# A change to a kernel

A Trainium2 kernel in raw Bass. Each change is traced through the code before it is run; then its result is given, and at the end why.

## The kernel

This version passes the check below. Parts that the changes do not touch are left out, as marked.

~~~python
from contextlib import ExitStack
import concourse.bass as bass
from concourse import mybir
ALU = mybir.AluOpType
ACT = mybir.ActivationFunctionType
F32 = mybir.dt.float32
BF16 = mybir.dt.bfloat16
I32 = mybir.dt.int32
AX = mybir.AxisListType.X
P = 128
H = 48
A = 40
EM = 32
# ... lines 14 to 16 left out
E = 400000
NB = -(-N // P)
NP = NB * P
LAST = N - (NB - 1) * P
J = E // P
# ... lines 22 to 32 stand in the diff
WR = H + 4
FMAX = 3.4028234663852886e38
# ... lines 35 to 42 stand in the diff
    def __call__(self, ins):
# ... lines 44 to 49 stand in the diff
    def leave(self, turns):
        assert self.n == self.per_turn, self.n
        self.base, self.n = 0, self.before + turns * self.per_turn
def bc(ap, dim, n):
    shape = list(ap.shape)
    shape[dim] = n
    return ap.to_broadcast(shape)
# ... lines 57 to 60 left out
def load_resident(nc, c, sem):
    d, r = c.d, c.r
    s_w, s_res, s_edge, s_edge_free, s_fill, s_iota, s_const, s_v, s_pe = (
        sem(n) for n in ("weight_loaded", "resident_loaded", "edge_loaded", "edge_cleared", "fill", "iota", "const", "load_dve", "load_pe"))
    with (
        nc.sbuf_tensor("iota_i", [P, P], I32) as iota_i,
        nc.sbuf_tensor("iota_p", [P, 1], I32) as iota_p,
        nc.sbuf_tensor("fall_scratch", [P, J], BF16) as scratch,
        nc.sbuf_tensor("falls", [P, 1], F32) as falls,
        nc.psum_tensor("falls_ps", [P, 512], F32) as falls_ps,
        nc.Block() as block,
    ):
        @block.sync
        def _(sp):
            sp.dma_start(r.src[:, 0:J], d.src.rearrange("(p j) -> p j", p=P)).then_inc(s_edge, 16)
# ... lines 76 to 86 left out
        def _(act):
            act.wait_ge(s_fill, 2)
            act.dma_start(r.x[:, 0:NB - 1, :], nodes(d.x[0:(NB - 1) * P, :])).then_inc(s_res, 16)
            act.dma_start(r.x[0:LAST, NB - 1, :], d.x[(NB - 1) * P:N, :]).then_inc(s_res, 16)
            act.dma_start(r.mult[:, 0:NB - 1], d.node_vec[0:(NB - 1) * P].rearrange("(b p) -> p b", p=P)).then_inc(s_res, 16)
            act.dma_start(r.mult[0:LAST, NB - 1:NB], d.node_vec[(NB - 1) * P:N].rearrange("(p o) -> p o", o=1)).then_inc(s_res, 16)
            act.wait_ge(s_res, 64)
        @block.gpsimd
        def _(gp):
# ... lines 96 to 100 left out
            gp.affine_select(out=r.ident[:, :], in_=r.ident[:, :], compare_op=ALU.not_equal, fill=1.0, base=0,
                             pattern=[[-1, P]], channel_multiplier=1).then_inc(s_const, 1)
            gp.affine_select(out=r.before[:, :], in_=r.ones[:, :], compare_op=ALU.is_gt, fill=0.0, base=0,
                             pattern=[[1, P]], channel_multiplier=-1).then_inc(s_const, 1)
        @block.tensor
        def _(pe):
            pe.wait_ge(s_v, 5)
            pe.matmul(falls_ps[:, 0:1], lhsT=r.ones[:, :], rhs=falls[:, :], start=True, stop=True).then_inc(s_pe, 1)
# ... lines 109 to 124 left out
def first_segments(nc, c, sem):
    r = c.r
    s_v, s_pe = sem("first_dve"), sem("first_pe")
    with (
        nc.sbuf_tensor("len_scratch", [P, J], BF16) as scratch,
        nc.sbuf_tensor("small", [P, 8], F32) as small,
        nc.sbuf_tensor("diag", [P, P], F32) as diag,
        nc.psum_tensor("full_ps", [P, 512], F32) as full_ps,
# ... lines 133 to 155 left out
        def _(pe):
            pe.wait_ge(s_v, 5)
            pe.matmul(full_ps[0:H, 0:P], lhsT=r.ones[:, 0:H], rhs=diag[:, :], start=True, stop=True).then_inc(s_pe, 1)
def layernorm_relu(nc, v, step, act_sem, dve_ready, h, x, tmp, stat, relu=True):
# ... lines 160 to 175 left out
class NodeProduct:
    CB = 4
    TURNS = (NB // CB) // 2
    def __init__(self, nc, ctx, sem, name, rhs, width):
        self.rhs, self.width = rhs, width
        self.place = ctx.enter_context(nc.sbuf_tensor(name + "_h", [P, 2, self.CB, H], F32))
        self.hT = ctx.enter_context(nc.sbuf_tensor(name + "_hT", [H, 2, self.CB * P], F32))
        self.tp = [ctx.enter_context(nc.psum_tensor(f"{name}_tp{s}", [H, self.CB * P], F32)) for s in range(2)]
        self.banks = 1 if width <= P else 2
# ... lines 185 to 187 left out
        self.placed, self.turned, self.back, self.made, self.taken, self.pe_go = (
            sem(f"{name}_{n}") for n in ("placed", "turned", "back", "made", "taken", "pe_go"))
# ... lines 190 to 238 left out
        sb = lambda n, s, t=F32: ctx.enter_context(nc.sbuf_tensor(n, s, t))
# ... lines 240 to 242 left out
        bias = sb("bias0", [P, 2, H])
        emb, embT, adT, embs = sb("emb", [NZ, EM]), sb("embT", [EM, NZ]), sb("adaptT", [EM, EM]), sb("embs", [NZ, 2 * EM])
        zrow, zhot = sb("zrow", [NZ, 2, CW], I32), sb("zhot", [NZ, 2, CW])
        rows = sb("rows0", [P, NB, W0])
        zps = [ctx.enter_context(nc.psum_tensor(f"zps{k}", [P, 7, 2 * EM], F32)) for k in range(2)]
        ld, zld, v_s, ready, rt, hs, ps, zh, zm, zt, wr = (
            sem(n) for n in ("l0_weights", "l0_types", "l0_dve", "l0_var", "l0_root", "l0_h", "l0_small_pe", "l0_hot", "l0_hot_mm",
                             "l0_hot_taken", "l0_rows_written"))
        np0 = NodeProduct(nc, ctx, sem, "n0", wT[:, :], 2 * H)
        block = ctx.enter_context(nc.Block())
# ... lines 253 to 302 left out
        def _(act):
            root(nc, act, ready, 1, rt, stat)
            np0.on_scalar(act)
# ... lines 306 to 323 left out
def sort_by_dst(nc, c, sem):
    d, r = c.d, c.r
    GB = 25
    GN = J // GB
    assert GB * GN == J
    F = 8
    with ExitStack() as ctx:
        sb = lambda n, s, t=F32: ctx.enter_context(nc.sbuf_tensor("so_" + n, s, t))
        orig, key, mask, scan, pos = sb("orig", [P, J]), sb("key", [P, J], BF16), sb("mask", [P, J], BF16), sb("scan", [P, J]), sb("pos", [P, J])
        cnt, tot, start, here = (sb(n, [P, P]) for n in ("cnt", "tot", "start", "here"))
        rec, idx, before_first = sb("rec", [P, GB, F]), sb("idx", [P, GB], I32), sb("before_first", [P, 1])
        rows = sb("rows", [P, GB, A])
        scan_i = scan[:, :].bitcast(I32)
        ps = ctx.enter_context(nc.psum_tensor("so_ps", [P, 2, 256], F32))
        it, od = sem("so_iota"), sem("so_orig")
        with nc.Block() as block:
            @block.gpsimd
            def _(gp):
                gp.iota(scan_i, pattern=[[1, J]], base=0, channel_multiplier=J).then_inc(it, 1)
            @block.vector
            def _(v):
                v.wait_ge(it, 1)
                v.tensor_copy(orig[:, :], scan_i).then_inc(od, 1)
                v.wait_ge(od, 1)
            @block.scalar
            def _(act):
                act.wait_ge(od, 1)
            @block.tensor
            def _(pe):
                pe.wait_ge(od, 1)
            @block.sync
            def _(sp):
                sp.wait_ge(od, 1)
# ... lines 357 to 361 left out
                def _(pe):
                    pe.wait_ge(counted, 1)
                    pe.matmul(ps[:, 0, 0:P], lhsT=r.ones[:, :], rhs=cnt[:, :], start=True, stop=True)
                    pe.matmul(ps[:, 1, 0:P], lhsT=r.before[:, :], rhs=cnt[:, :], start=True, stop=True).then_inc(based, 1)
# ... lines 366 to 411 left out
                def _(gp):
                    with gp.Fori(0, GN) as i:
                        gp.wait_ge(ready, i + 1)
                        gp.sem_inc(go, 1)
                        for b in range(GB):
                            gp.indirect_dma_start(array, bass.IndirectOffsetOnAxis(ap=idx[:, b:b + 1], axis=0), rec[:, b, :], None).then_inc(moved, 16)
# ... lines 418 to 432 left out
                def _(v):
                    v.memset(before_first[:, :], -1.0).then_inc(cleared, 1)
                    for k, to in enumerate((r.src[:, 0:J], r.dst[:, 1:], r.gidx_i, r.w, orig[:, :])):
                        v.wait_ge(ld, 16 * (k + 1))
                        v.tensor_copy(to, pos[:, :]).then_inc(conv, 1)
                    v.wait_ge(ld, 96)
                    v.tensor_copy(r.dst[:, 0:1], before_first[:, :]).then_inc(conv, 1)
                    v.wait_ge(conv, 6)
        ready, gathered, stored, go = (sem("so_" + n) for n in ("attr_ready", "attr_gathered", "attr_stored", "attr_go"))
        with nc.Block() as block:
            @block.vector
            def _(v):
                with v.Fori(0, GN) as i:
                    v.tensor_scalar(idx[:, :], orig[:, bass.ds(i * GB, GB)], 0.0, None, ALU.add).then_inc(ready, 1)
                    v.wait_ge(stored, i * 16 + 16)
            @block.gpsimd
            def _(gp):
                with gp.Fori(0, GN) as i:
                    gp.wait_ge(ready, i + 1)
                    gp.sem_inc(go, 1)
                    for b in range(GB):
                        gp.indirect_dma_start(rows[:, b, :], None, d.attr, bass.IndirectOffsetOnAxis(ap=idx[:, b:b + 1], axis=0)).then_inc(gathered, 16)
            @block.sync
            def _(sp):
                attr_v = d.attr_sorted.rearrange("(p j) c -> p j c", p=P)
                with sp.Fori(0, GN) as i:
                    sp.wait_ge(gathered, i * (16 * GB) + 16 * GB)
                    sp.dma_start(attr_v[:, bass.ds(i * GB, GB), :], rows[:, :, :]).then_inc(stored, 16)
                sp.wait_ge(stored, 16 * GN)
def gather_reduce(nc, c, sem, name, table, width, state_dram, largest):
    d, r = c.d, c.r
    first = largest
    HB = B // 2
# ... lines 466 to 468 left out
    with ExitStack() as ctx:
        sb = lambda n, s, t=F32: ctx.enter_context(nc.sbuf_tensor(name + n, s, t))
        ring, idx, state, flag = sb("ring", [P, 2, B, width]), sb("idx", [P, 2, B], I32), sb("state", [P, 2, B, H]), sb("flag", [P, 2, B])
        gathered = [sem(f"{name}_gathered{s}") for s in range(2)]
        stored = [sem(f"{name}_state_stored{s}") for s in range(2)]
        kept = [sem(f"{name}_emb_stored{s}") for s in range(2)]
        idx_ready, pool_go, state_ready, emb_ready, dv = (sem(f"{name}_{n}") for n in ("idx_ready", "pool_go", "state_ready", "emb_ready", "dve"))
        if first:
            emb = sb("emb", [P, 2, B, EM])
            hot = sb("hot", [P, 2, HB, P + NB], BF16)
            dsti = sb("dsti", [P, 2, B], I32)
# ... lines 480 to 486 stand in the diff
            hot_ready, hot_used, counted, base_made, zeroed, zero_ready, pe_done = (
                sem(f"{name}_{n}") for n in ("hot_ready", "hot_used", "counted", "base_made", "zeroed", "zero_ready", "pe_done"))
        block = ctx.enter_context(nc.Block())
        @block.gpsimd
        def _(gp):
            def gather(s, nb):
                for b in range(nb):
                    gp.indirect_dma_start(ring[:, s, b, :], None, table,
                                          bass.IndirectOffsetOnAxis(ap=idx[:, s, b:b + 1], axis=0)).then_inc(gathered[s], 16)
            with gp.Fori(0, NI) as i:
                for s in range(2):
                    gp.wait_ge(idx_ready, i * 2 + (s + 1))
                    gp.sem_inc(pool_go, 1)
                    gather(s, B)
            gp.wait_ge(idx_ready, 2 * NI + 1)
            gather(0, TAIL)
        @block.sync
        def _(sp):
            state_v = state_dram[0:E, :].rearrange("(p j) c -> p j c", p=P)
            emb_v = d.emb_edge.rearrange("(p j) c -> p j c", p=P) if first else None
            for s in range(2):
                sp.sem_inc(stored[s], 16)
                if first:
                    sp.sem_inc(kept[s], 16)
            def store(g, s, nb):
                if first:
                    sp.wait_ge(emb_ready, g + 1)
                    sp.dma_start(emb_v[:, bass.ds(g * B, nb), :], emb[:, s, 0:nb, :]).then_inc(kept[s], 16)
                sp.wait_ge(state_ready, g + 1)
                sp.dma_start(state_v[:, bass.ds(g * B, nb), :], state[:, s, 0:nb, :]).then_inc(stored[s], 16)
# ... lines 517 to 520 left out
            for s in range(2):
                sp.wait_ge(stored[s], 16 * (NI + 2 - s))
                if first:
                    sp.wait_ge(kept[s], 16 * (NI + 2 - s))
        @block.vector
        def _(v):
# ... lines 527 to 529 left out
            def stage(g, s):
                v.tensor_scalar(idx[:, s, :], r.src[:, bass.ds(g * B, B)], 0.0, None, ALU.add).then_inc(idx_ready, 1)
            def reduce(i, s, nb):
                g = i * 2 + s
                if largest:
                    step(v.tensor_scalar(flag[:, s, 0:nb], r.same[:, bass.ds(g * B, nb)], 2.0, -1.0, ALU.mult, ALU.add))
# ... lines 536 to 563 stand in the diff
            for s in range(2):
                stage(s, s)
            if first:
                v.sem_inc(hot_used, 2)
# ... lines 568 to 571 left out
            def turn(i, extra):
                for s in range(2):
                    reduce(i, s, B)
                    if first:
# ... lines 576 to 582 stand in the diff
                    step.enter(i, 2 * (B + 1))
                    turn(i, None)
                step.leave(NI)
                reduce(NI, 0, TAIL)
            else:
# ... lines 588 to 592 left out
                def rank_block(i, s):
# ... lines 594 to 596 left out
                    step(v.scalar_tensor_tensor(scan[:, :], key[:, :], r.iota[:, bass.ds(b, 1)], scan[:, :], ALU.is_equal, ALU.mult))
                    step(v.tensor_tensor(r.pos, r.pos, scan[:, :], ALU.add))
                with v.Fori(0, TA) as i:
                    step.enter(i, 2 * (B + 4 + QB))
                    turn(i, count_blocks)
# ... lines 602 to 612 stand in the diff
                step(v.tensor_tensor(here[:, :], start[:, :], base_ps[:, 1, 0:P], ALU.add))
                step(v.memset(r.pos, 0.0))
                with v.Fori(TA, NI) as i:
                    step.enter(i - TA, 2 * (B + 4 + 4))
# ... lines 617 to 623 stand in the diff
                step(v.tensor_scalar(keyi, r.pos_i, P - 1, None, ALU.bitwise_and))
                step(v.tensor_scalar(r.pos_i, r.pos_i, 7, None, ALU.arith_shift_right))
                step(v.scalar_tensor_tensor(r.pos_i, keyi, float(XR), r.pos_i, ALU.mult, ALU.add))
        if first:
            @block.scalar
            def _(act):
                def keep(i, s, nb):
                    act.wait_ge(gathered[s], (i + 1) * (16 * B) if nb == B else NI * 16 * B + 16 * nb)
                    act.wait_ge(kept[s], i * 16 + 16)
                    act.activation(emb[:, s, 0:nb, :], ring[:, s, 0:nb, H:], ACT.Copy).then_inc(emb_ready, 1)
                act.wait_ge(zero_ready, 2)
# ... lines 635 to 642 stand in the diff
                act.wait_ge(zeroed, 64 * NI)
            @block.tensor
            def _(pe):
                pe.wait_ge(zero_ready, 2)
                pe.matmul(cnt_ps[:, 0:NB], lhsT=zb[:, :], rhs=zb[:, 0:NB], start=True, stop=False, skip_group_check=True)
                def columns(i, s, half, nb):
                    pe.wait_ge(hot_ready, i * 4 + (2 * s + half + 1))
                    for b in range(nb):
                        last = pe.matmul(cnt_ps[:, 0:NB], lhsT=hot[:, half, b, 0:P], rhs=hot[:, half, b, P:], start=False, stop=False,
                                         skip_group_check=True)
                    last.then_inc(hot_used, 1)
# ... lines 654 to 661 left out
                pe.matmul(base_ps[:, 1, 0:P], lhsT=r.before[:, :], rhs=cnt[:, :], start=True, stop=True).then_inc(base_made, 1)
# ... lines 663 to 665 left out
def mend_and_take(nc, c, sem, name, state_dram, largest, ends, out):
    d, r = c.d, c.r
    with ExitStack() as ctx:
        sb = lambda n, s, t=F32: ctx.enter_context(nc.sbuf_tensor(name + n, s, t))
        last, lastT, flagT, carry, carried, row = (sb("last", [P, H]), sb("lastT", [H, P]), sb("flagT", [H, P]), sb("carry", [H, P + 1]),
# ... lines 671 to 673 left out
        ld, rd, dv, pt, mended, taken, started, stored = (sem(f"{name}_{n}") for n in ("last", "row", "dve", "pe", "mended", "taken", "started", "stored"))
        block = ctx.enter_context(nc.Block())
        @block.sync
        def _(sp):
            sp.dma_start(last[:, :], state_dram[0:E, :].rearrange("(p j) c -> p j c", p=P)[:, J - 1, :]).then_inc(ld, 16)
            sp.wait_ge(ld, 16)
        @block.tensor
        def _(pe):
            pe.wait_ge(ld, 16)
            pe.transpose(tps[0:H, 0:P], last[:, :], r.ident[:, :]).then_inc(pt, 1)
            pe.wait_ge(started, 1)
            pe.transpose(t2s[:, 0:H], carry[:, 0:P], r.ident[0:H, 0:H]).then_inc(pt, 1)
# ... lines 686 to 705 left out
        def _(gp):
            gp.indirect_dma_start(row[:, :], None, state_dram, bass.IndirectOffsetOnAxis(ap=r.mend_read[:, :], axis=0)).then_inc(rd, 16)
            gp.wait_ge(mended, 1)
            gp.indirect_dma_start(state_dram, bass.IndirectOffsetOnAxis(ap=r.mend_write[:, :], axis=0), row[:, :], None).then_inc(stored, 16)
            gp.wait_ge(stored, 16)
            for b in range(NB):
                gp.indirect_dma_start(out[:, b, :], None, state_dram, bass.IndirectOffsetOnAxis(ap=ends[:, b:b + 1], axis=0)).then_inc(taken, 16)
            gp.wait_ge(taken, 16 * NB)
def rows_of_dst(nc, c, sem):
    r = c.r
    with (
        nc.sbuf_tensor("rd_a", [P, 5, NB], F32) as w,
        nc.sbuf_tensor("rd_node", [P, NB], I32) as node,
# ... lines 719 to 721 left out
        pt, dv, it = sem("rd_pe"), sem("rd_dve"), sem("rd_iota")
        @block.gpsimd
        def _(gp):
            gp.iota(node[:, :], pattern=[[P, NB]], base=E, channel_multiplier=1).then_inc(it, 1)
        @block.tensor
        def _(pe):
            pe.matmul(ps[:, 0, 0:NB], lhsT=r.before[:, :], rhs=r.deg[:, :], start=True, stop=True)
            pe.matmul(ps[:, 1, 0:NB], lhsT=r.ones[:, :], rhs=r.deg[:, :], start=True, stop=True).then_inc(pt, 1)
# ... lines 730 to 749 left out
        rows = ctx.enter_context(nc.sbuf_tensor("rows1", [P, NB, WX], F32))
        block = ctx.enter_context(nc.Block())
        dv, ready, rt, rows_ready, wr, angle, sine = (sem("f0_" + n) for n in ("dve", "var", "root", "rows", "written", "angle", "sine"))
# ... lines 753 to 773 left out
        def _(act):
            root(nc, act, ready, 1, rt, stat)
            act.wait_ge(angle, 1)
            act.activation(r.cut, r.cut, ACT.Sin).then_inc(sine, 1)
        @block.sync
        def _(sp):
            sp.wait_ge(rows_ready, 1)
            sp.dma_start(nodes(d.rows1), rows[:, :, :]).then_inc(wr, 16)
            sp.wait_ge(wr, 16)
        @block.gpsimd
        def _(gp):
            gp.wait_ge(rows_ready, 1)
            sc = sem("f0_scattered")
            for b in range(NB):
                gp.indirect_dma_start(d.spread, bass.IndirectOffsetOnAxis(ap=r.starts[:, b:b + 1], axis=0), rows[:, b, :], None).then_inc(sc, 16)
            gp.wait_ge(sc, 16 * NB)
# ... lines 790 to 794 left out
        def _(sp):
            sp.dma_start(nodes(d.out[0:(NB - 1) * P, :]), r.x[:, 0:NB - 1, :]).then_inc(done, 16)
            sp.dma_start(d.out[(NB - 1) * P:N, :], r.x[0:LAST, NB - 1, :]).then_inc(done, 16)
            sp.wait_ge(done, 32)
def layer1_edges(nc, c, sem):
# ... lines 800 to 802 left out
    with ExitStack() as ctx:
        sb = lambda n, s, t=F32: ctx.enter_context(nc.sbuf_tensor("e1" + n, s, t))
        spread, attr, emb = sb("spread", [P, 2, B, WX]), sb("attr", [P, 2, B, A]), sb("emb", [P, 2, B, EM])
        row = sb("row", [P, 2, B, WX])
        same = sb("same", [P, 2, B])
# ... lines 808 to 811 left out
        ps = lambda n: [ctx.enter_context(nc.psum_tensor(f"e1{n}{s}", [P, 512], F32)) for s in range(2)]
# ... lines 813 to 818 left out
        block = ctx.enter_context(nc.Block())
# ... lines 820 to 915 left out
        def _(v):
# ... lines 917 to 924 left out
            def group(i, s, nb, first=False):
                g = i * 2 + s
                cols = bass.ds(g * B, nb)
                step(v.tensor_scalar(same[:, s, 0:nb], r.same[:, cols], 1.0, None, ALU.mult))
                v.wait_ge(spread_in[s], i * 16 + 16)
                for b in range(nb):
                    prev = row[:, s, b - 1, :] if b else row[:, 1 - s, B - 1, :]
# ... lines 932 to 946 left out
                for k in range(-(-nb // SB)):
# ... lines 948 to 950 left out
                    ins = v.tensor_tensor(gate[:, 0:n, :], gp_ps[q][:, 0:n * H].rearrange("p (b f) -> p b f", f=H),
# ... lines 952 to 959 left out
            with v.Fori(1, NI) as i:
                step.enter(i - 1, 2 * (1 + B + 3 + 6 + 3 * KB))
                for s in range(2):
                    group(i, s, B)
            step.leave(NI - 1)
# ... lines 965 to 975 stand in the diff
        nc.Block() as block,
    ):
# ... lines 978 to 984 stand in the diff
            for k in range(r.offset.shape[1] // W):
                pe.wait_ge(dv, 2 if k < 2 else k + 1)
                pe.matmul(cnt[0:1, k % 2, 0:W], lhsT=r.ones[0:NB, 0:1], rhs=ge[0:NB, k * W:(k + 1) * W], start=True, stop=True).then_inc(pt, 1)
        @block.vector
        def _(v):
            step = Steps(v, dv)
            v.wait_ge(pt, 1)
            step(v.tensor_copy(first[:, :], ft[:, 0:P]))
            v.wait_ge(it, 1)
            step(v.tensor_scalar(ge[:, :], tile[:, :], first[:, 0:1], None, ALU.is_ge))
# ... lines 995 to 1116 stand in the diff
        block = ctx.enter_context(nc.Block())
        @block.sync
        def _(sp):
            sp.dma_start(vec[:, 0, :], bcast_row(d.gamma)).then_inc(ld, 16)
            sp.dma_start(vec[:, 1, :], bcast_row(d.beta)).then_inc(ld, 16)
            sp.dma_start(w[:, :], d.W_2).then_inc(ld, 16)
            sp.wait_ge(ld, 48)
            sp.wait_ge(done, 1)
            sp.dma_start(nodes(d.rows2), r.a[:, :, :]).then_inc(wr, 16)
            sp.wait_ge(wr, 16)
# ... lines 1127 to 1132 stand in the diff
            step(v.tensor_tensor(r.a[:, :, :], r.a[:, :, :], y[:, :, :], ALU.add))
            layernorm_relu(nc, v, step, (rt, 1), ready, y[:, :, :], r.a[:, :, :], tmp, stat, relu=False)
            v.wait_ge(ld, 48)
            step(v.tensor_tensor(y[:, :, :], y[:, :, :], bc(vec[:, 0:1, :], 1, NB), ALU.mult))
# ... lines 1137 to 1148 left out
        def _(act):
            for k in range(3):
                root(nc, act, ready, k + 1, rt, stat)
            prod.on_scalar(act)
        @block.tensor
        def _(pe):
            pe.wait_ge(ld, 48)
            prod.on_tensor(pe, r.ident)
def layer2_finish(nc, c, sem):
    d, r = c.d, c.r
    with ExitStack() as ctx:
        sb = lambda n, s, t=F32: ctx.enter_context(nc.sbuf_tensor("f2" + n, s, t))
# ... lines 1161 to 1164 left out
        ld, dv, ready, rt = (sem("f2_" + n) for n in ("w_in", "dve", "var", "root"))
        wr = [sem(f"f2_written{s}") for s in range(2)]
        prod = NodeProduct(nc, ctx, sem, "n3", w[:, :], NR * H)
        block = ctx.enter_context(nc.Block())
# ... lines 1169 to 1183 left out
        def _(v):
# ... lines 1185 to 1194 left out
            def take(g, s, nb, rows):
                v.wait_ge(wr[s], (g - s) * 8 + 16)
                for k, part in enumerate(rows):
                    n = part.shape[1]
                    last = v.tensor_copy(y[:, s, k * prod.per:k * prod.per + n, :], part)
# ... lines 1200 to 1202 left out
        def _(act):
            root(nc, act, ready, 1, rt, stat)
            prod.on_scalar(act)
        @block.tensor
        def _(pe):
            pe.wait_ge(ld, 32)
            prod.on_tensor(pe, r.ident)
def layer3_finish(nc, c, sem, acc):
    d, r = c.d, c.r
    ld, dv = sem("f3_b_in"), sem("f3_dve")
    with nc.sbuf_tensor("f3b", [P, 1, H], F32) as b, nc.Block() as block:
        @block.sync
        def _(sp):
            sp.dma_start(b[:, 0, :], bcast_row(d.b_3)).then_inc(ld, 16)
            sp.wait_ge(ld, 16)
        @block.vector
        def _(v):
            step = Steps(v, dv)
            step(v.tensor_tensor(r.x[:, :, :], r.x[:, :, :], acc[:, :, 0:H], ALU.add))
            v.wait_ge(ld, 16)
            step(v.tensor_tensor(r.x[:, :, :], r.x[:, :, :], bc(b[:, :, :], 1, NB), ALU.add))
def gnn(nc, x, src, dst, edge_attr_40, edge_type_4, edge_weight, node_type_119, node_vec, theta_w, theta_b, phi_w, phi_b,
# ... lines 1225 to 1227 left out
    d.x, d.src, d.dst, d.attr, d.edge_type, d.edge_weight, d.node_type, d.node_vec = (
        x, src, dst, edge_attr_40, edge_type_4, edge_weight, node_type_119, node_vec)
    d.theta_w, d.theta_b, d.phi_w, d.phi_b, d.emb, d.adaptW = theta_w, theta_b, phi_w, phi_b, emb, adaptW
    d.W1, d.b1, d.W2, d.b2, d.gamma, d.beta, d.W_2, d.b_2, d.W_3, d.b_3, d.out = W1, b1, W2, b2, gamma, beta, W_2, b_2, W_3, b_3, out
    def dram(name, shape):
        return nc.dram_tensor(name, shape, F32, kind="Internal").ap()
    d.rows0 = dram("rows0_dram", (NP, W0))
# ... lines 1235 to 1241 stand in the diff
    d.rows3 = dram("rows3_dram", (NP * NR, H))
    d.attr_sorted = dram("attr_sorted_dram", (E, A))
    d.sorted_records = [dram(f"sorted{k}_dram", (E, 8)) for k in range(2)]
    with ExitStack() as ctx:
        ctx.enter_context(nc.allow_non_contiguous_dma("small loads, one value at a time"))
        used = []
        def sem(name):
            used.append(nc.alloc_semaphore(name=name))
            return used[-1]
        def renew_semaphores():
            nc.clear_and_free_semaphores(used)
            nc.all_engine_barrier()
# ... lines 1254 to 1264 stand in the diff
        r.mend_read, r.mend_write, r.first_dst = res("mend_read", [P, 1], I32), res("mend_write", [P, 1], I32), res("first_dst", [P, 1], I32)
# ... lines 1266 to 1272 stand in the diff
            sort_by_dst(nc, c, sem)
        renew_semaphores()
        first_segments(nc, c, sem)
        layer0_tables(nc, c, sem)
        gather_reduce(nc, c, sem, "g0", d.rows0, W0, d.state, True)
        rows_of_dst(nc, c, sem)
        layer0_finish(nc, c, sem)
# ... lines 1280 to 1288 stand in the diff
            return store_x(nc, c, sem)
        renew_semaphores()
        gather_reduce(nc, c, sem, "g2", d.rows2, H, d.state2, False)
        layer2_finish(nc, c, sem)
# ... lines 1293 to 1299 stand in the diff
        'L0_gnn_theta_b', 'L0_gnn_phi_w', 'L0_gnn_phi_b', 'L1_gnn_W1', 'L1_gnn_b1', 'L1_gnn_W2', 'L1_gnn_b2', 'L1_gnn_emb',
        'L1_gnn_adaptW', 'L1_gnn_gamma', 'L1_gnn_beta', 'L2_gnn_W', 'L2_gnn_b', 'L3_gnn_W', 'L3_gnn_b']
# ... lines 1302 to 1320 left out
~~~

## The check

Each version is built for the chip and then run in the instruction-level simulator with its race detector on. The run must end, and the outputs must be finite and agree with the reference within bounds. A version can fail by a data race, a semaphore race, a deadlock, NaN or inf, wrong values, a read of memory that it has not written, or a refusal by the build. The simulator fills memory that was never written with NaN and refuses most reads of bytes that still belong to an earlier tile.

## Change 1, to the kernel above

~~~diff
--- before.py
+++ after.py
@@ -22,11 +22,11 @@
 B = 24
 NI = J // (2 * B)
 TAIL = J - 2 * NI * B
-T = 3224
+T = 3328
 BT = 26
 NT = T // (2 * BT)
-XR = 3250
-ZR = XR // NI
+SR = 3250
+XR = 3380
 TP = T + 2 * BT
 W0 = H + EM
 WX = H + 1 + EM
@@ -35,8 +35,8 @@
 EPS = 1e-5
 PI = 3.141592653589793
 JP = J + 2 * B
-assert J * P == E and 2 * NI * B + TAIL == J and T >= J + NB and 2 * NT * BT == T
-assert ZR * NI == XR and XR >= T and XR * P >= E + NP
+assert J * P == E and 2 * NI * B + TAIL == J and T >= J + 2 * NB and 2 * NT * BT == T
+assert SR % (2 * NI) == XR % (2 * NI) == 0 and XR >= T and SR * P >= E + NP
 class Steps:
     def __init__(self, eng, sem):
         self.eng, self.sem, self.n, self.base = eng, sem, 0, 0
@@ -44,6 +44,9 @@
         ins.then_inc(self.sem, 1)
         self.n += 1
         self.eng.wait_ge(self.sem, self.base + self.n)
+    def wait_last(self, behind=0):
+        self.n += 1
+        self.eng.wait_ge(self.sem, self.base + (self.n - behind))
     def enter(self, i, per_turn):
         self.before, self.per_turn = self.n, per_turn
         self.base, self.n = i * per_turn + self.before, 0
@@ -480,7 +483,7 @@
             key, mask, scan = sb("key", [P, J], BF16), sb("mask", [P, J], BF16), sb("scan", [P, J])
             keyi = scan[:, :].bitcast(I32)
             cnt, tot, tiles_i, start, here = sb("cnt", [P, P]), sb("tot", [P, P]), sb("tiles_i", [P, P], I32), sb("start", [P, P]), sb("here", [P, P])
-            zero = sb("zero", [P, ZR // 2 * WX])
+            zero = sb("zero", [P, SR // (2 * NI) * WX])
             zb = sb("zb", [P, P], BF16)
             cnt_ps = ctx.enter_context(nc.psum_tensor(name + "cnt_ps", [P, 512], F32))
             base_ps = ctx.enter_context(nc.psum_tensor(name + "base_ps", [P, 2, 256], F32))
@@ -536,28 +539,24 @@
                     step(v.tensor_scalar(flag[:, s, 0:nb], flag[:, s, 0:nb], FMAX, None, ALU.mult))
                 else:
                     step(v.tensor_scalar(flag[:, s, 0:nb], r.same[:, bass.ds(g * B, nb)], 1.0, None, ALU.mult))
+                if first:
+                    for q, (op, val) in enumerate(((ALU.arith_shift_right, 7), (ALU.bitwise_and, P - 1))):
+                        step(v.tensor_scalar(dsti[:, q, 0:nb], r.dst[:, bass.ds(g * B + 1, nb)], val, None, op))
                 v.wait_ge(gathered[s], (i + 1) * (16 * B) if nb == B else NI * 16 * B + 16 * nb)
                 v.wait_ge(stored[s], i * 16 + 16)
                 for b in range(nb):
                     prev = state[:, s, b - 1, :] if b else state[:, 1 - s, B - 1, :]
-                    ins = v.scalar_tensor_tensor(state[:, s, b, :], prev, flag[:, s, b:b + 1], ring[:, s, b, 0:H], op0, op1)
-                    step(ins)
+                    v.scalar_tensor_tensor(state[:, s, b, :], prev, flag[:, s, b:b + 1], ring[:, s, b, 0:H], op0, op1).then_inc(dv, 1)
+                    if first:
+                        half, k = divmod(b, HB)
+                        if k == 0:
+                            v.wait_ge(hot_used, i * 4 + (2 * s + half + 1))
+                        v.tensor_scalar(hot[:, half, k, 0:P], r.iota16[:, :], dsti[:, 1, b:b + 1], None, ALU.is_equal)
+                        hot_last = v.tensor_scalar(hot[:, half, k, P:], r.iota16[:, 0:NB], dsti[:, 0, b:b + 1], None, ALU.is_equal)
+                        if k == HB - 1 or b == nb - 1:
+                            hot_last.then_inc(hot_ready, 1)
+                    step.wait_last()
                 v.sem_inc(state_ready, 1)
-            def onehots(i, s, nb, half, n_after):
-                g = i * 2 + s
-                v.wait_ge(hot_used, i * 4 + (2 * s + half + 1))
-                for b in range(half * HB, min(nb, (half + 1) * HB)):
-                    v.tensor_scalar(hot[:, half, b - half * HB, 0:P], r.iota16[:, :], dsti[:, 1, b:b + 1], None, ALU.is_equal)
-                    v_last = v.tensor_scalar(hot[:, half, b - half * HB, P:], r.iota16[:, 0:NB], dsti[:, 0, b:b + 1], None, ALU.is_equal)
-                    yield_last = v_last
-                yield_last.then_inc(hot_ready, 1)
-            def count(i, s, nb):
-                g = i * 2 + s
-                for q, (op, val) in enumerate(((ALU.arith_shift_right, 7), (ALU.bitwise_and, P - 1))):
-                    step(v.tensor_scalar(dsti[:, q, 0:nb], r.dst[:, bass.ds(g * B + 1, nb)], val, None, op))
-                onehots(i, s, nb, 0, None)
-                if nb > HB:
-                    onehots(i, s, nb, 1, None)
             step(v.memset(state[:, 1, B - 1, :], neutral))
             if first:
                 v.memset(zero[:, :], 0.0).then_inc(zero_ready, 1)
@@ -576,7 +575,6 @@
                         v.wait_ge(emb_ready, i * 2 + (s + 1))
                     stage((i + 1) * 2 + s, s)
                     if first:
-                        count(i, s, B)
                         extra(i, s)
             if not first:
                 with v.Fori(0, NI) as i:
@@ -602,11 +600,11 @@
                 step.leave(TA)
                 v.sem_inc(counted, 1)
                 v.wait_ge(base_made, 1)
-                step(v.tensor_scalar(tot[:, :], base_ps[:, 0, 0:P], float(P - 1), None, ALU.add))
+                step(v.tensor_scalar(tot[:, :], base_ps[:, 0, 0:P], float(2 * P - 1), None, ALU.add))
                 step(v.tensor_copy(tiles_i[:, :], tot[:, :]))
-                step(v.tensor_scalar(tiles_i[:, :], tiles_i[:, :], 7, None, ALU.arith_shift_right))
+                step(v.tensor_scalar(tiles_i[:, :], tiles_i[:, :], 8, None, ALU.arith_shift_right))
                 step(v.tensor_copy(tot[:, :], tiles_i[:, :]))
-                step(v.tensor_scalar(tot[:, :], tot[:, :], 1.0, None, ALU.max))
+                step(v.tensor_scalar(tot[:, :], tot[:, :], 1.0, 2.0, ALU.max, ALU.mult))
                 step(v.tensor_tensor_scan(start[:, :], tot[:, :], tot[:, :], 0.0, ALU.add, ALU.bypass))
                 step(v.tensor_tensor(r.first_tile[:, :], start[:, :], tot[:, :], ALU.subtract))
                 step(v.tensor_scalar(start[:, :], r.first_tile[:, :], float(P), -1.0, ALU.mult, ALU.add))
@@ -617,7 +615,6 @@
                     turn(i, rank_block)
                 step.leave(NI - TA)
                 reduce(NI, 0, TAIL)
-                count(NI, 0, TAIL)
                 v.wait_ge(pe_done, 1)
                 step(v.tensor_copy(r.deg[:, :], cnt_ps[:, 0:NB]))
                 step(v.tensor_copy(r.pos_i, r.pos))
@@ -635,8 +632,8 @@
                 with act.Fori(0, NI) as i:
                     for s in range(2):
                         keep(i, s, B)
-                        for array, width in ((d.spread, WX), (d.records, WR)):
-                            part = ZR // 2 * width
+                        for array, rows, width in ((d.spread, SR, WX), (d.records, XR, WR)):
+                            part = rows // (2 * NI) * width
                             act.dma_start(array.rearrange("(p j) c -> p (j c)", p=P)[:, bass.ds((i * 2 + s) * part, part)],
                                           zero[:, 0:part]).then_inc(zeroed, 16)
                 keep(NI, 0, TAIL)
@@ -965,11 +962,11 @@
             group(NI, 0, TAIL)
 def tile_blocks(nc, c, sem):
     r = c.r
-    W = 496
+    W = 512
     assert r.offset.shape[1] % W == 0
     with (
-        nc.sbuf_tensor("tb_tile", [P, T // 13 * 16], I32) as tile,
-        nc.sbuf_tensor("tb_ge", [P, T // 13 * 16], F32) as ge,
+        nc.sbuf_tensor("tb_tile", [P, T // BT * 16], I32) as tile,
+        nc.sbuf_tensor("tb_ge", [P, T // BT * 16], F32) as ge,
         nc.sbuf_tensor("tb_first", [P, P], F32) as first,
         nc.psum_tensor("tb_ft", [P, 512], F32) as ft,
         nc.psum_tensor("tb_n", [P, 2, 512], F32) as cnt,
@@ -978,7 +975,7 @@
         it, pt, dv = sem("tb_iota"), sem("tb_pe"), sem("tb_dve")
         @block.gpsimd
         def _(gp):
-            gp.iota(tile[:, :], pattern=[[13, T // 13], [1, 16]], base=0, channel_multiplier=0).then_inc(it, 1)
+            gp.iota(tile[:, :], pattern=[[BT, T // BT], [2, 16]], base=0, channel_multiplier=0).then_inc(it, 1)
         @block.tensor
         def _(pe):
             pe.transpose(ft[:, 0:P], r.first_tile[:, :], r.ident[:, :]).then_inc(pt, 1)
@@ -995,122 +992,149 @@
             for k in range(r.offset.shape[1] // W):
                 v.wait_ge(pt, k + 2)
                 step(v.tensor_scalar(r.offset[0:1, k * W:(k + 1) * W], cnt[0:1, k % 2, 0:W], -1.0, float(H + 1), ALU.add, ALU.mult))
-def load_offsets(nc, v, offset, g, half):
+def load_offsets(nc, v, offset, g):
     _, vals = nc.values_load_multi_w_load_instructions(
-        offset[0:1, bass.ds(g * 32 + half * 16, 13)], engines=[v.engine], min_val=0, max_val=(NB - 1) * (H + 1),
+        offset[0:1, bass.ds(g * 16, BT // 2)], engines=[v.engine], min_val=0, max_val=(NB - 1) * (H + 1),
         skip_runtime_bounds_check_because="a block's number times a row's width, from tile_blocks")
     return vals
-def sum_by_src(nc, c, sem, name, table, acc, width):
+def sum_by_src(nc, c, sem, name, table, accs, width):
     d, r = c.d, c.r
     lay1 = table is None
-    GT = T // BT
+    lanes = len(accs)
+    RS = 4 if lay1 else 2
+    TURNS = T // BT // RS
+    HT = BT // 2
+    assert TURNS * RS * BT == T
     with ExitStack() as ctx:
         sb = lambda n, s, t=F32: ctx.enter_context(nc.sbuf_tensor(name + n, s, t))
-        ring = sb("ring", [P, 2, BT, WR if lay1 else H])
-        hot = sb("hot", [P, 2, BT, P])
-        banks = [[ctx.enter_context(nc.psum_tensor(f"{name}ps{s}{k}", [P, 512], F32)) for k in range(3)] for s in range(2)]
-        landed = [sem(f"{name}_landed{s}") for s in range(2)]
-        free, hot_ready, summed, kept, go, dv, idx_ready, pe_go = (sem(f"{name}_{n}") for n in ("free", "hot_ready", "summed", "kept", "go", "dve", "idx_ready", "pe_go"))
+        ring = sb("ring", [P, RS, BT, WR if lay1 else H])
+        hot = sb("hot", [P, 4, HT, P])
+        banks = [[ctx.enter_context(nc.psum_tensor(f"{name}ps{s}{k}", [P, 512], F32)) for k in range(2)] for s in range(2)]
+        landed = [sem(f"{name}_landed{q}") for q in range(RS)]
+        free, hot_ready, summed, kept, go, dv, idx_ready, diff_ready, abs_done, sp_go = (
+            sem(f"{name}_{n}") for n in ("free", "hot_ready", "summed", "kept", "go", "dve", "idx_ready", "diff_ready", "abs_done", "sp_go"))
         if not lay1:
             idx, small = sb("idx", [P, 2, BT], I32), sb("small", [P, 2, BT])
         block = ctx.enter_context(nc.Block())
+        def sums(s, k):
+            return banks[s][k // 10][:, k % 10 * width:(k % 10 + 1) * width]
+        def groups(eng, body):
+            with eng.Fori(0, TURNS) as i:
+                for q in range(RS):
+                    body(i, q, i * RS + q)
         if lay1:
             @block.sync
             def _(sp):
                 rec_v = d.records.rearrange("(p j) c -> p j c", p=P)
-                def load(g, s):
-                    sp.wait_ge(summed, g + 1)
-                    sp.wait_ge(kept, g + 1)
-                    sp.dma_start(ring[:, s, :, :], rec_v[:, bass.ds(g * BT, BT), :]).then_inc(landed[s], 16)
-                with sp.Fori(0, NT) as i:
-                    for s in range(2):
-                        load(i * 2 + s, s)
-                load(GT, 0)
-                sp.wait_ge(landed[0], 16 * (NT + 1))
-                sp.wait_ge(landed[1], 16 * NT)
+                def load(i, q, g):
+                    halves = g * 2 + 2
+                    sp.wait_ge(summed, halves)
+                    sp.wait_ge(kept, halves)
+                    sp.sem_inc(sp_go, 1)
+                    sp.dma_start(ring[:, q, :, :], rec_v[:, bass.ds(g * BT, BT), :]).then_inc(landed[q], 16)
+                groups(sp, load)
+                for q in range(RS):
+                    sp.wait_ge(landed[q], 16 * TURNS)
+            @block.gpsimd
+            def _(gp):
+                def differences(i, q, g):
+                    gp.wait_ge(landed[q], i * 16 + 16)
+                    for half in range(2):
+                        gp.wait_ge(summed, i * (2 * RS) + (2 * q + half + 5))
+                        gp.sem_inc(go, 1)
+                        gp.tensor_tensor(hot[:, 2 * (q % 2) + half, :, :], bc(r.iota[:, :].unsqueeze(1), 1, HT),
+                                         bc(ring[:, q, half * HT:(half + 1) * HT, H + 3:H + 4], 2, P), ALU.subtract).then_inc(diff_ready, 1)
+                groups(gp, differences)
             @block.scalar
             def _(act):
-                act.sem_inc(kept, 2)
-                with act.Fori(0, NT) as i:
-                    for s in range(2):
-                        act.wait_ge(landed[s], i * 16 + 16)
-                        act.sem_inc(go, 1)
-                        cols = bass.ds((i * 2 + s) * BT, BT)
-                        act.activation(r.w3[:, cols], ring[:, s, :, H + 1], ACT.Copy)
-                        act.activation(r.row3[:, cols], ring[:, s, :, H + 2], ACT.Copy)
-                        act.activation(r.lo3[:, cols], ring[:, s, :, H + 3], ACT.Copy).then_inc(kept, 1)
+                act.sem_inc(kept, 2 * RS)
+                def finish(i, q, g):
+                    for half in range(2):
+                        u = i * (2 * RS) + (2 * q + half)
+                        flat = hot[:, 2 * (q % 2) + half, :, :].rearrange("p b f -> p (b f)")
+                        act.wait_ge(diff_ready, u + 1)
+                        act.activation(flat, flat, ACT.Abs).then_inc(abs_done, 1)
+                        if half == 0:
+                            cols = bass.ds(g * BT, BT)
+                            act.activation(r.w3[:, cols], ring[:, q, :, H + 1], ACT.Copy)
+                            act.activation(r.row3[:, cols], ring[:, q, :, H + 2], ACT.Copy)
+                            act.activation(r.lo3[:, cols], ring[:, q, :, H + 3], ACT.Copy).then_inc(kept, 2)
+                        act.wait_ge(abs_done, u + 1)
+                        act.activation(flat, flat, ACT.Relu, bias=1.0, scale=-1.0).then_inc(hot_ready, 1)
+                groups(act, finish)
         else:
             @block.gpsimd
             def _(gp):
-                with gp.Fori(0, NT) as i:
-                    for s in range(2):
-                        gp.wait_ge(idx_ready, i * 2 + (s + 1))
-                        gp.sem_inc(go, 1)
-                        for b in range(BT):
-                            gp.indirect_dma_start(ring[:, s, b, :], None, table,
-                                                  bass.IndirectOffsetOnAxis(ap=idx[:, s, b:b + 1], axis=0)).then_inc(landed[s], 16)
+                def gather(i, q, g):
+                    gp.wait_ge(idx_ready, i * RS + (q + 1))
+                    gp.sem_inc(go, 1)
+                    for b in range(BT):
+                        gp.indirect_dma_start(ring[:, q, b, :], None, table,
+                                              bass.IndirectOffsetOnAxis(ap=idx[:, q, b:b + 1], axis=0)).then_inc(landed[q], 16)
+                groups(gp, gather)
         @block.tensor
         def _(pe):
-            pe.sem_inc(summed, 2)
-            with pe.Fori(0, NT) as i:
-                for s in range(2):
-                    g = i * 2 + s
-                    pe.wait_ge(landed[s], (i + 1) * (16 if lay1 else 16 * BT))
-                    pe.wait_ge(hot_ready, g + 1)
-                    pe.wait_ge(free, g + 1)
-                    for b in range(BT):
-                        last = pe.matmul(banks[s][b // 10][:, b % 10 * width:(b % 10 + 1) * width], lhsT=hot[:, s, b, :], rhs=ring[:, s, b, 0:width],
-                                         start=True, stop=True)
+            pe.sem_inc(summed, 8)
+            def products(i, q, g):
+                pe.wait_ge(landed[q], (i + 1) * (16 if lay1 else 16 * BT))
+                pe.wait_ge(free, g + 1)
+                for half in range(2):
+                    pe.wait_ge(hot_ready, i * (2 * RS) + (2 * q + half + 1))
+                    for k in range(HT):
+                        b = half * HT + k
+                        last = pe.matmul(sums(q % 2, b // 2), lhsT=hot[:, 2 * (q % 2) + half, k, :], rhs=ring[:, q, b, 0:width],
+                                         start=b % 2 == 0, stop=b % 2 == 1)
                     last.then_inc(summed, 1)
+            groups(pe, products)
         @block.vector
         def _(v):
             step = Steps(v, dv)
             v.sem_inc(free, 2)
-            def onehots(i, g, s):
-                if lay1:
-                    v.wait_ge(landed[s], i * 16 + 16)
-                    v.tensor_tensor(hot[:, s, :, :], bc(r.iota[:, :].unsqueeze(1), 1, BT), bc(ring[:, s, :, H + 3:H + 4], 2, P),
-                                    ALU.is_equal).then_inc(hot_ready, 1)
-                else:
-                    step(v.tensor_scalar(small[:, 0, :], r.lo3[:, bass.ds(g * BT, BT)], 1.0, None, ALU.mult))
-                    step(v.tensor_scalar(small[:, 1, :], r.w3[:, bass.ds(g * BT, BT)], 1.0, None, ALU.mult))
-                    for b in range(BT):
-                        ins = v.tensor_scalar(hot[:, s, b, :], r.iota[:, :], small[:, 0, b:b + 1], small[:, 1, b:b + 1], ALU.is_equal, ALU.mult)
-                    step(ins)
-                    v.sem_inc(hot_ready, 1)
+            def onehots(g, s):
+                step(v.tensor_scalar(small[:, 0, :], r.lo3[:, bass.ds(g * BT, BT)], 1.0, None, ALU.mult))
+                step(v.tensor_scalar(small[:, 1, :], r.w3[:, bass.ds(g * BT, BT)], 1.0, None, ALU.mult))
+                for half in range(2):
+                    for k in range(HT):
+                        b = half * HT + k
+                        last = v.tensor_scalar(hot[:, 2 * s + half, k, :], r.iota[:, :], small[:, 0, b:b + 1], small[:, 1, b:b + 1],
+                                               ALU.is_equal, ALU.mult)
+                    last.then_inc(hot_ready, 1)
+                v.wait_ge(hot_ready, g * 2 + 2)
             def stage(g, s):
                 v.tensor_scalar(idx[:, s, :], r.row3[:, bass.ds(g * BT, BT)], 0.0, None, ALU.add).then_inc(idx_ready, 1)
-            step(v.memset(acc[:, :, :], 0.0))
-            flat = acc[:, :, :].rearrange("p b f -> p (b f)")
+            for part in accs:
+                step(v.memset(part[:, :, :], 0.0))
+            flat = [part[:, :, :].rearrange("p b f -> p (b f)") for part in accs]
             if not lay1:
                 for q in (r.w3, r.lo3):
                     step(v.memset(q[:, T:], 0.0))
                 step(v.memset(r.row3[:, T:], 0))
                 for s in range(2):
                     stage(s, s)
-            onehots(0, 0, 0)
-            with v.Fori(0, NT) as i:
-                step.enter(i, 2 * BT + (0 if lay1 else 6))
-                for s in range(2):
-                    g = i * 2 + s
-                    onehots(i + s, g + 1, 1 - s)
-                    for half in range(2):
-                        offs = load_offsets(nc, v, r.offset, g, half)
-                        if half == 0:
-                            v.wait_ge(summed, g + 3)
-                        for k in range(13):
-                            b = half * 13 + k
-                            part = flat[:, bass.ds(offs[k], width)]
-                            step(v.tensor_tensor(part, part, banks[s][b // 10][:, b % 10 * width:(b % 10 + 1) * width], ALU.add))
-                    v.sem_inc(free, 1)
-                    if not lay1:
-                        stage(g + 2, s)
-            step.leave(NT)
+                onehots(0, 0)
+            def add(i, q, g):
+                if not lay1:
+                    onehots(g + 1, 1 - q)
+                offs = load_offsets(nc, v, r.offset, g)
+                v.wait_ge(summed, g * 2 + 10)
+                for k in range(BT // 2):
+                    part = flat[k % lanes][:, bass.ds(offs[k], width)]
+                    v.tensor_tensor(part, part, sums(q % 2, k), ALU.add).then_inc(dv, 1)
+                    step.wait_last(behind=0 if k == BT // 2 - 1 else lanes - 1)
+                v.sem_inc(free, 1)
+                if not lay1:
+                    stage(g + 2, q)
+            with v.Fori(0, TURNS) as i:
+                step.enter(i, RS * (BT // 2 + (0 if lay1 else 2)))
+                for q in range(RS):
+                    add(i, q, i * RS + q)
+            step.leave(TURNS)
 def layer1_finish(nc, c, sem, acc):
     d, r = c.d, c.r
     with ExitStack() as ctx:
         sb = lambda n, s, t=F32: ctx.enter_context(nc.sbuf_tensor("f1" + n, s, t))
         stat, y, vec, w = sb("stat", [P, 4, NB]), sb("y", [P, NB, H]), sb("vec", [P, 2, H]), sb("w", [H, H])
+        acc, acc2 = acc
         tmp = acc[:, :, 0:H]
         ld, dv, ready, rt, done, wr = (sem("f1_" + n) for n in ("w_in", "dve", "var", "root", "done", "written"))
         prod = NodeProduct(nc, ctx, sem, "n2", w[:, :], H)
@@ -1127,6 +1151,7 @@
         @block.vector
         def _(v):
             step = Steps(v, dv)
+            step(v.tensor_tensor(acc[:, :, :], acc[:, :, :], acc2[:, :, :], ALU.add))
             step(v.tensor_scalar(stat[:, 0, :], acc[:, :, H], 1e-8, None, ALU.max))
             step(v.reciprocal(stat[:, 0, :], stat[:, 0, :]))
             step(v.tensor_tensor(y[:, :, :], acc[:, :, 0:H], bc(stat[:, 0, :].unsqueeze(2), 2, H), ALU.mult))
@@ -1235,7 +1260,7 @@
     d.emb_edge = dram("emb_edge_dram", (E, EM))
     d.state = dram("state0_dram", (E + P, H))
     d.state2 = dram("state2_dram", (E + P, H))
-    d.spread = dram("spread_dram", (XR * P, WX))
+    d.spread = dram("spread_dram", (SR * P, WX))
     d.records = dram("records_dram", (XR * P, WR))
     d.rows1 = dram("rows1_dram", (NP, WX))
     d.rows2 = dram("rows2_dram", (NP, H))
@@ -1254,11 +1279,14 @@
             used.clear()
         def res(name, shape, t=F32):
             return ctx.enter_context(nc.sbuf_tensor("r_" + name, shape, t))
-        r.src, r.same, r.dst = res("src", [P, JP], I32), res("same", [P, J]), res("dst", [P, J + 1], I32)
+        r.src, r.same = res("src", [P, JP], I32), res("same", [P, J])
+        dst_and_e2 = res("dst_and_e2", [P, J + 1 + NB * EM])
+        r.dst = dst_and_e2[:, 0:J + 1].bitcast(I32)
         r.w3, r.lo3, r.row3 = res("w", [P, TP]), res("gidx", [P, TP]), res("pos", [P, TP], I32)
         r.w, r.gidx, r.pos_i = r.w3[:, 0:J], r.lo3[:, 0:J], r.row3[:, 0:J]
         r.gidx_i, r.pos = r.pos_i, r.pos_i.bitcast(F32)
-        r.x, r.a, r.e2, r.mult = res("x", [P, NB, H]), res("a", [P, NB, H]), res("e2", [P, NB, EM]), res("mult", [P, NB])
+        r.x, r.a, r.mult = res("x", [P, NB, H]), res("a", [P, NB, H]), res("mult", [P, NB])
+        r.e2 = dst_and_e2[:, J + 1:].rearrange("p (b f) -> p b f", b=NB)
         r.ident, r.ones, r.before, r.iota, r.iota16 = (res("ident", [P, P]), res("ones", [P, P]), res("before", [P, P]), res("iota", [P, P]),
                                                        res("iota16", [P, P], BF16))
         r.part, r.full, r.first_tile, r.deg = res("part", [P, 1]), res("full", [H, P]), res("first_tile", [P, P]), res("deg", [P, NB])
@@ -1266,7 +1294,7 @@
         r.unsorted = res("unsorted", [P, 1], I32)
         r.dinv = res("dinv", [P, NB])
         r.ends, r.starts = res("ends", [P, NB], I32), res("starts", [P, NB], I32)
-        r.cut = r.dst[:, 0:J].bitcast(F32)
+        r.cut = dst_and_e2[:, 0:J]
         load_resident(nc, c, sem)
         unsorted = nc.values_load(r.unsorted[0:1, 0:1], min_val=0, max_val=1)
         with nc.If(unsorted > 0):
@@ -1280,9 +1308,10 @@
         if stop == 0:
             return store_x(nc, c, sem)
         layer1_edges(nc, c, sem)
-        r.offset = res("offset", [1, T // 13 * 16], I32)
+        r.offset = res("offset", [1, T // BT * 16], I32)
         tile_blocks(nc, c, sem)
-        with nc.sbuf_tensor("acc1", [P, NB, H + 1], F32) as acc:
+        with nc.sbuf_tensor("acc1", [P, NB, H + 1], F32) as acc_even:
+            acc = (acc_even, dst_and_e2[:, 0:NB * (H + 1)].rearrange("p (b f) -> p b f", b=NB))
             sum_by_src(nc, c, sem, "s1", None, acc, H + 1)
             layer1_finish(nc, c, sem, acc)
         if stop == 1:
@@ -1293,7 +1322,7 @@
         if stop == 2:
             return store_x(nc, c, sem)
         with nc.sbuf_tensor("acc3", [P, NB, H + 1], F32) as acc:
-            sum_by_src(nc, c, sem, "s3", d.rows3, acc, H)
+            sum_by_src(nc, c, sem, "s3", d.rows3, (acc,), H)
             layer3_finish(nc, c, sem, acc)
         store_x(nc, c, sem)
 _INS = ['x', 'src', 'dst', 'edge_attr_40', 'edge_type_4', 'edge_weight', 'node_type_119', 'node_vec', 'L0_gnn_theta_w',
~~~

### Trace

1. The hunks in order.
- Constants: T 3328, XR 3380, new SR 3250, TP 3380; the asserts change.
- `Steps.wait_last(behind)` is added.
- `zero` is sized from SR.
- `gather_reduce`: the `dsti` steps and one-hot writes move from `count` into `reduce`; `count` is removed, the tail call included.
- Tile arithmetic: 255, shift 8, doubled.
- Clearing of `d.spread` and `d.records` has separate row counts.
- `tile_blocks`: W 512, iota `[[BT, 128],[2,16]]`.
- `load_offsets`: 13 values per group.
- `sum_by_src`: four ring slots for layer 1, hot `[4,13,128]`, four PSUM banks, paired matmuls, GpSimd and ScalarE building one-hots, two accumulators.
- `layer1_finish` adds `acc2`.
- Residents: `dst_and_e2` merges `dst` and `e2`; `r.offset` is 2048 wide.
- The s3 call passes `(acc,)`.

2. Constants. J=3125, NI=65, TAIL=5. SR/130=25 and XR/130=26, both exact. N is not printed; the old assert gives NB ≤ 99, so 3125+2·99=3323 ≤ 3328. NT=64 and 2·64·26=3328. SR·128=416000 is the old spread size. All asserts hold.

3. Clearing. Spread part is 25·81=2025 and records part is 26·52=1352; `zero` is 2025 wide. The last index 129 ends at 130·25=3250 and 130·26=3380. Four DMAs a turn give `64 * NI`. Complete.

4. Does the moved one-hot code keep the `Steps` count? With `first`, a group makes 2 flag, 2 `dsti` and 24 `wait_last` counts, so B+4, which `2 * (B + 4 + QB)` and `2 * (B + 4 + 4)` expect. Without `first` it is 1+24. The state instruction increments `dv` and `wait_last` raises n by one. The `Steps` constructor line here is left out.

5. Hot buffers. Half u=4i+2s+half waits `hot_used` ≥ u+1 with 2 pre-added, so halves up to u-2 are consumed. u=0 and 1 pass at once; u=2 needs one PE half, whose `hot_ready` was raised at k=11 of half 0. The tail (nb=5) raises `hot_ready` once at b=4, value 261=65·4+1. No cycle. The middle PE lines are left out but face the same increment sequence.

6. Is `dsti` overwritten while the last one-hot still reads it? After b=23, `wait_last` covers only the state instruction. Before the next `dsti` write stand two flag steps, each waited on `dv`. VectorE's queue is strict FIFO, as the Trainium skill's PSUM page states, and the held step is behind the one-hot. The `step(...)` on `flag[:, s, 0:nb]` closes it. The removed `count` took its `hot_used` waits and steps with it, and both are present in `reduce`.

7. Positions. `(n+255)>>8`, max 1, times 2: each block gets an even tile count. The total over real blocks is at most 3125+2·NB. Empty blocks above NB come afterwards in the scan. The record index reaches at most 127·3380+3327, inside 432640 rows. Padding records are zero.

8. `tile_blocks`. 2048/512=4 passes; each output fills one bank of `cnt` exactly. PE waits dv ≥ k+1 for k≥2; k=2 needs step 3, which read pass 0. Entry g·16+k describes tile 26g+2k, which is the first of pair k. `load_offsets` reads 13 from g·16. Both tiles of a pair share a block because block starts are even. The index agrees.

9. Layer 1 ring. Group g loads slot g%4 after `summed` ≥ 2g+2; with 8 pre-added that means group g-4 is done. `kept` starts at 8 and rises by 2, the same bound. g=0..3 ask 2..8 and pass; g=4 asks 10, group 0; g=127 asks 256, group 123. GpSimd's ring reads precede `diff_ready`, `hot_ready` and `summed`. Is an increment of 2 on an activation legal? The Trainium skill's overview says compute semaphores increment by 1, as a general constraint; the passing kernel uses `sem_inc(hot_used, 2)`, which is a different form. No printed refusal follows, so this stays a build risk.

10. Layer 1 hot. With u=8i+2q+half, the slot is u%4. GpSimd waits `summed` ≥ u+5, so half u-4 is multiplied. u=3 asks 8, already there; u=4 asks 9, half 0. ScalarE waits `diff_ready` u+1, runs Abs, waits `abs_done` u+1, then Relu(1-|d|) raises `hot_ready`. Integer differences give exactly 1 or 0. GpSimd touches only SBUF. The bias 1.0 is an immediate by the ScalarE page's account. ScalarE does not wait `landed`, but `diff_ready` follows GpSimd's `landed` wait.

11. PSUM. Thirteen sums: ten of 49 (490 floats) in bank 0, three in bank 1. Even b starts, odd b accumulates directly after, including b=12 and 13 across halves. A later start clears bits, not data, in that bank (PSUM page). PE waits `free` ≥ g+1, hence group g-2 added; VectorE waits `summed` ≥ 2g+10, exactly group g. PE therefore writes the other pair of banks while VectorE reads.

12. Two accumulators. Before k issues, the wait after k-1 with behind=1 proves k-2 complete, the last user of that lane. k=12 waits all before `free`. Counts are 4·13=52 in s1 and 2·(13+2)=30 in s3, as `enter` says. s3 has one lane, behind 0.

13. s3 one-hots. `onehots(g+1, 1-q)` overwrites group g-1's hot, and `add(g-1)` waited for those products. `small` is protected by `wait_ge(hot_ready, g*2+2)`. The last one-hot columns are 3328..3353 and the last stage ends at 3380=TP; all three tails are memset. `idx` is rewritten only after `summed`, hence after all 26 landings.

14. Aliasing. `acc2` takes 49·NB floats of 3126+32·NB; at NB=98 that is 4802 of 6262. It covers dst, cut and part of e2. After `layer1_edges` no printed line reads them; the unprinted tails of `layer1_finish` and layer 2 cannot be checked. Both halves are memset before use, in a new block.

15. Space, at an assumed NB=98. Residents: 12692+12500+25048+40560+37632+five NB vectors 1960+ident..iota 2048+256+full 512+first_tile 512+small 20=133740. s1 adds offset 8192, acc 19208, ring 21632, hot 26624: 209396. g0 adds 15360+192+9216+192+6144+10848+192+12500+12500+2560+8100+256=78060, giving 211800. The limit is about 208 KiB, about 212,800 bytes. At NB=99 it is about 212380. Padding to 32 bytes would add roughly 400, still below at NB=98. Tight by about 1 KiB. `layer1_edges` cannot be totalled.

16. No fault was found. The tightest points are g0 space and the activation's increment of 2. The riskiest access is the GpSimd overwrite of hot, closed by `gp.wait_ge(summed, i * (2 * RS) + (2 * q + half + 5))`. The version is expected to pass; a build refusal is the most likely alternative.

Verdict before the run: it passes the check (chance of passing: 77 in 100).

### Result

The version passed the check.

## Why change 1 passed

A near version failed with a data race:

~~~text
RaceCondition: Single-core race (core 0)
WRITE(s3small) without proper synchronization with prior op READ(s3small) which is DVE instruction #21606, but this WRITE is only synchronized with DVE instructions through #21605.
Prior Instruction I-7581 : DVE TensorScalarPtr wait:S[s3_dve]>=6 out=[dt.float32@s3hot_set:[[6656, 128], [1, 128]]] in=[dt.float32@r_iota_set:[[128, 128], [1, 128]], dt.float32@s3small_set:[[52, 128], [1, 1]], dt.float32@s3small_set+26:[[52, 128], [1, 1]]] op0=AluOpType.is_equal reverse0=False op1=AluOpType.mult reverse1=False apply_transpose=False is_tensor_scalar_addr=False is_scalar_tensor_tensor=False is_tensor_tensor_scan=False negate_second_output=False 
[cut]
~~~

From that version to this one:

~~~diff
--- before.py
+++ after.py
@@ -1100,4 +1100,5 @@
                                                ALU.is_equal, ALU.mult)
                     last.then_inc(hot_ready, 1)
+                v.wait_ge(hot_ready, g * 2 + 2)
             def stage(g, s):
                 v.tensor_scalar(idx[:, s, :], r.row3[:, bass.ds(g * BT, BT)], 0.0, None, ALU.add).then_inc(idx_ready, 1)
~~~

The easiest place to break is `small` in the third layer. `onehots` writes it with two `step`ped instructions, and 26 one-hot instructions then read it. Those reads carry no `dv` increment. The previous kernel put `step(ins)` on the last one. Here only `last.then_inc(hot_ready, 1)` remains, once per half, so before the second call rewrites `small` VectorE needs a wait that covers these reads, here the one on `hot_ready`, or an explicit drain.

The near version lacked `v.wait_ge(hot_ready, g * 2 + 2)`. Its message names a read that waits `S[s3_dve]>=6`: one accumulator memset, three tail memsets and two `small` writes. Its scalars are `s3small` at 0 and +26, so it is b=0 of `onehots(0, 0)`. The unordered write is likely the first `small` write of `onehots(1, 1)`, which follows at once in the first trip. With the line, the wait asks for 2, the second half's last instruction.

For every later pair of calls, the second call of the first trip included, the `dv` waits of `add` lie between one call's reads and the next call's writes. The message's "through #21605" treats completion of an instruction as covering earlier DVE ones. The same rule covers `dsti`: completed `flag` steps stand before its rewrite. The deciding rule, that VectorE's queue order alone does not order its write after its own earlier read, comes from the message. Whether the near version would go wrong on a chip is not run.

The trace in hindsight. The forecast was right. Step 13 names the deciding line, `wait_ge(hot_ready, g*2+2)`, though it does not say that only the first pair of calls needs it; step 6 finds the matching cover for `dsti`. Steps 4, 5 and 14 rest partly on left-out lines, and step 15 on an assumed NB of 98. The pass settles for the build and simulator that the space fits and that `.then_inc(kept, 2)` on an activation is accepted; it says nothing about either on a chip. Step 16 ranked the GpSimd overwrite of `hot` as riskiest, while the near version failed on `small`.

To carry over. When a waited increment on the last reader of a scratch tile is replaced by a signal meant for another engine, check that the writing engine also waits past that reader before the next write, especially between the call before a loop and the first call inside it.
